# A change to a kernel

A Trainium2 kernel in raw Bass. Each change is traced through the code before it is run; then its result is given, and at the end why.

## The inputs

From the reference program:

~~~python
kernel_name = 'mk_adaln_d1_jaxref_r4_8d4f0b'
~~~

The reference program's inputs, by name, type and shape:

~~~text
L0_attn_x: float32 [8, 512, 256]
L0_attn_Wq: float32 [256, 256]
L0_attn_bq: float32 [256]
L0_attn_Wk: float32 [256, 256]
L0_attn_bk: float32 [256]
L0_attn_Wv: float32 [256, 256]
L0_attn_bv: float32 [256]
L0_attn_Wo: float32 [256, 256]
L0_attn_bo: float32 [256]
L0_ffn_weight: float32 [256, 256]
L0_ffn_bias: float32 [256]
L0_c: float32 [8, 256]
L0_wmod: float32 [256, 1536]
~~~

## The kernel

This version passes the check below. Parts that the changes do not touch are left out, as marked.

~~~python
from contextlib import ExitStack
import concourse.bass as bass
from concourse import mybir
ALU = mybir.AluOpType
ACT = mybir.ActivationFunctionType
F32 = mybir.dt.float32
F32R = mybir.dt.float32r
F8 = mybir.dt.float8e4
I32 = mybir.dt.int32
AX_X = mybir.AxisListType.X
P = 128
HEADS = 16
LN_EPS = 1e-5
BLOCK = 32
FP6_MAX = 7.5
MX_EPS = 1e-30
TO_E4M3 = 64.0
TIE_DOWN = -(2.0 ** -21) / TO_E4M3
def adaln_block(nc, x, wq, bq, wk, bk, wv, bv, wo, bo, wf, bf, cond, wmod, out):
    B, L, D = x.shape
    NT = L // P
    NC = D // P
    DH = D // HEADS
    HC = HEADS // NC
    INV_SCALE = 1.0 / float(DH) ** 0.5
    NB = D // BLOCK
    MODS = wmod.shape[1] // D
    assert P % DH == 0 and L == 512 and D == 256
    OFFS = [0]
    while 2 * max(OFFS[-1], 1) < L or OFFS[-1] == 0:
        OFFS.append(max(1, 2 * OFFS[-1]))
    NO = len(OFFS)
    assert NO == 10
    SLOT = [2 * (n % 4) + n // 4 for n in range(8)] + [8, 10]
    NS = 11
    REST = NS
    SLOTS = NS + 1
    SCOL = 192
    CHUNKS = SLOTS // 4
    QK_POOL = [3, 6, 7, 9]
    QK_DVE = [n for n in range(NO) if n not in QK_POOL]
    V_EARLY = 2
    V_AT, HT_AT, XDT_AT, FFN_AT, SUM_AT = [0, 0, 1, 2], 3, 7, [9, 9, 9, 10], [5, 6, 10]
    QK_AT = {0: [2], 1: [4], 2: [5], 3: [8]}
    QUANT_AT, DEQUANT_AT, RESULT_AT = 3, 5, 9
    PV_POOL = [0, 2, 4, 6, 8]
    PV_DVE = [n for n in range(NO) if n not in PV_POOL]
    ORDER = [0, 1, REST] + list(range(2, NO))
    SETS = [[0, 1, 2, 3], [4, 5, 6, 7], [8, 9]]
    GABO, GA, GB, GBBF, CB, SB = range(6)
    NROWS, NATT = 6, 2
    rows_dram = nc.dram_tensor("mod_rows", [B, NROWS, D], F32, kind="Internal")
    cols_dram = nc.dram_tensor("mod_cols", [B, P, 2 * NC], F32, kind="Internal")
    with ExitStack() as ctx:
        def sb(name, shape, dt=F32):
            return ctx.enter_context(nc.sbuf_tensor(name, shape, dt))
        def sem(name):
            return ctx.enter_context(nc.semaphore(name))
        ps01, ps23, ps45, ps67 = (ctx.enter_context(nc.psum_tensor(f"ps{i}", [P, 2, 512], F32)) for i in range(4))
        ident = sb("ident", [P, P])
# ... lines 61 to 102 left out
        stats2 = sb("stats2", [P, NT, 6])
# ... lines 104 to 122 left out
        x_res_b = sb("x_res_b", [P, NT, D])
        x1 = sb("x1", [P, NT, D])
        x1_b = sb("x1_b", [P, NT, D])
# ... lines 126 to 134 left out
        outb = sb("outb", [P, NT, D])
# ... lines 136 to 147 left out
        s_rowsa = sem("attention_rows_loaded")
        s_rowsf = sem("ffn_rows_loaded")
        s_xres = sem("x_res_loaded")
        s_out = sem("out_stored")
# ... lines 152 to 154 left out
        s_ln2 = sem("layer_norm2_dve_step")
# ... lines 156 to 181 left out
        s_acc0 = sem("acc_started")
        s_pv = sem("pv_product_done")
        s_pvadd = sem("pv_dve_step")
        s_pvpool = sem("pv_pool_added")
        s_o = sem("attention_out_ready")
        s_wog = sem("wo_gated")
        s_wfg = sem("wf_gated")
        s_xrb = sem("x_res_biased")
        s_yp = sem("y_in_psum")
        s_x1 = sem("x1_ready")
        s_x1b = sem("x1_biased")
        s_post = sem("post_dve_step")
        s_x1n = sem("x1_norm_ready")
        s_mod = sem("x1_norm_scaled")
        s_h2 = sem("h2_ready")
# ... lines 197 to 201 left out
        s_ffp = sem("ffn_in_psum")
        s_outb = sem("out_ready")
        CONST_SUM = 5 + 4 * NC
        CONST_BC = CONST_SUM + 3
        CONST_ALL = CONST_BC + NO - 1
        SETUP_COLS, SETUP_ROWS = 12, 19
        NLN1, NRS1, NLN2, NRS2 = 3, 2, 3, 2
        NPOST = 3
        NSM = 5
        TILE = [(t // 2, (t % 2) * D) for t in range(NT)]
        QK_N, QP_N, PV_N = len(QK_DVE), len(QK_POOL), NO
        PP_N, PD_N = len(PV_POOL), len(PV_DVE)
        def by_token(ps):
            return ps[:, :, :].rearrange("p k (t c) -> p (k t) c", c=D)
        def over(small, n):
            return small.unsqueeze(2).broadcast_to([small.shape[0], small.shape[1], n])
        def iterations(eng, step):
            step(-2, True, False, False, False)
            step(-1, True, True, False, False)
            step(0, True, True, True, False)
            step(1, True, True, True, True)
            with eng.Fori(2, B - 2) as b:
                step(b, True, True, True, True)
            step(B - 2, False, True, True, True)
            step(B - 1, False, False, True, True)
            step(B, False, False, False, True)
        def first(b):
            return isinstance(b, int) and b == 0
        block = ctx.enter_context(nc.Block())
        @block.sync
        def _(sp):
            sp.dma_start(cond_sb[:, :], cond).then_inc(s_small, 16)
            sp.dma_start(brow[:, 0, :], bo.partition_broadcast(B)).then_inc(s_small, 16)
            sp.dma_start(brow[:, 1, :], bf.partition_broadcast(B)).then_inc(s_small, 16)
            for i, v in enumerate((bq, bk, bv)):
                sp.dma_start(bias_rows[NC * i:NC * i + NC, :], v.rearrange("(c p) -> c p", p=P)).then_inc(s_small, 16)
            sp.dma_start(x_in[:, :, :], x[0].rearrange("(t p) c -> p t c", p=P)).then_inc(s_xin, 16)
            sp.dma_start(wmod_sb[:, :, :], wmod.rearrange("(k p) n -> p k n", p=P)).then_inc(s_wmod, 16)
            for i, v in enumerate((wq, wk, wv, wo, wf)):
                sp.dma_start(w_raw[:, i, :, :], v.rearrange("(c p) k -> p c k", p=P)).then_inc(s_wld, 16)
            sp.dma_start(x_res[:, :, :], x[0].rearrange("(t p) c -> p t c", p=P)).then_inc(s_xres, 16)
            sp.wait_ge(s_cset, SETUP_COLS)
            sp.dma_start(cols_dram.ap().rearrange("b p k -> p b k"), cols8[:, :, :]).then_inc(s_spill, 16)
            sp.wait_ge(s_cset, SETUP_ROWS)
            sp.dma_start(rows_dram.ap(), rows8[:, :, :]).then_inc(s_spill, 16)
            sp.wait_ge(s_spill, 32)
            sp.dma_start(cols[:, :], cols_dram.ap()[0]).then_inc(s_cols, 16)
            sp.dma_start(rows_att[:, :, :], rows_dram.ap()[0, 0:NATT].partition_broadcast(P)).then_inc(s_rowsa, 16)
            sp.dma_start(rows_ffn[:, :, :], rows_dram.ap()[0, NATT:].partition_broadcast(P)).then_inc(s_rowsf, 16)
            def loads(b):
                sp.wait_ge(s_xnorm, b)
                sp.dma_start(x_in[:, :, :], x[b].rearrange("(t p) c -> p t c", p=P)).then_inc(s_xin, 16)
            def col_loads(b):
                sp.wait_ge(s_hT, b)
                sp.dma_start(cols[:, :], cols_dram.ap()[b]).then_inc(s_cols, 16)
            def step(b, ahead, pre, post):
                if ahead:
                    loads(b + 3)
                if post:
                    sp.wait_ge(s_x1b, b)
                    sp.wait_ge(s_wfg, b)
                    sp.wait_ge(s_h2, b)
                    sp.dma_start(rows_ffn[:, :, :],
                                 rows_dram.ap()[b, NATT:].partition_broadcast(P)).then_inc(s_rowsf, 16)
                if ahead:
                    col_loads(b + 3)
                if post:
                    sp.wait_ge(s_outb, b)
                    sp.dma_start(out[b - 1].rearrange("(t p) c -> p t c", p=P), outb[:, :, :]).then_inc(s_out, 16)
                if pre:
                    sp.wait_ge(s_wog, b + 1)
                    sp.wait_ge(s_xrb, b + 1)
                    sp.dma_start(x_res[:, :, :], x[b + 1].rearrange("(t p) c -> p t c", p=P)).then_inc(s_xres, 16)
                    sp.dma_start(rows_att[:, :, :],
                                 rows_dram.ap()[b + 1, 0:NATT].partition_broadcast(P)).then_inc(s_rowsa, 16)
            for b in (1, 2):
                loads(b)
                col_loads(b)
            step(0, True, True, False)
            with sp.Fori(1, B - 3) as b:
                step(b, True, True, True)
            step(B - 3, False, True, True)
            step(B - 2, False, True, True)
            step(B - 1, False, False, True)
            sp.wait_ge(s_outb, B)
            sp.dma_start(out[B - 1].rearrange("(t p) c -> p t c", p=P), outb[:, :, :]).then_inc(s_out, 16)
            sp.wait_ge(s_out, 16 * B)
        @block.gpsimd
        def _(pool):
            nc.gpsimd.memset(ident[:, :], 0.0).then_inc(s_const, 1)
            pool.wait_ge(s_const, 1)
            nc.gpsimd.affine_select(out=ident[:, :], in_=ident[:, :], compare_op=ALU.not_equal, fill=1.0, base=0,
                                    pattern=[[-1, P]], channel_multiplier=1).then_inc(s_const, 1)
            nc.gpsimd.memset(tie[:, :], TIE_DOWN).then_inc(s_const, 1)
            nc.gpsimd.memset(minus_half[:, :], -0.5).then_inc(s_const, 1)
            nc.gpsimd.memset(sel_sum[:, :, :, :], 1.0).then_inc(s_const, 1)
            pool.wait_ge(s_const, 5)
            n = 5
            for half_ in range(2):
                for c in range(NC):
# ... lines 302 to 305 left out
                    n += 1
                    pool.wait_ge(s_const, n)
                    nc.gpsimd.affine_select(out=v, in_=v, compare_op=ALU.is_ge, fill=0.0, base=DH - 1 - DH * base,
                                            pattern=[[DH, 32]], channel_multiplier=-1).then_inc(s_const, 1)
# ... lines 310 to 312 left out
            for part in range(2):
                pool.wait_ge(s_const, CONST_SUM + 1 + part)
                v = sel_bc_f[:, :, :, :].rearrange("p s c (g k) -> p s (c g) k", k=DH)
                nc.gpsimd.affine_select(out=v, in_=v, compare_op=ALU.not_equal, fill=1.0, base=-16 * part,
                                        pattern=[[-32, 4], [-1, HEADS], [0, DH]],
                                        channel_multiplier=1).then_inc(s_const, 1)
            for n in range(1, NO):
                nc.gpsimd.memset(prod[:, n, :, 0:OFFS[n]], 0.0).then_inc(s_const, 1)
            def gate_projection(b):
                pool.wait_ge(s_rowsa, 16 * b + 16)
                if first(b):
                    pool.wait_ge(s_wTe, 5)
                else:
                    pool.wait_ge(s_yp, b)
                nc.gpsimd.tensor_tensor(wo_g[:, :, :], wT[:, 3, :, :],
                                        rows_att[:, GA:GA + 1, :].broadcast_to([P, NC, D]), ALU.mult).then_inc(s_wog, 1)
            def bias_x(b):
                pool.wait_ge(s_xres, 16 * b + 16)
                if not first(b):
                    pool.wait_ge(s_x1, b)
                nc.gpsimd.tensor_tensor(x_res_b[:, :, :], x_res[:, :, :],
                                        rows_att[:, GABO:GABO + 1, :].broadcast_to([P, NT, D]),
                                        ALU.add).then_inc(s_xrb, 1)
            def ffn_row(i):
                return rows_ffn[:, i - NATT:i - NATT + 1, :]
            def gate_ffn(b):
                if not first(b):
                    pool.wait_ge(s_ffp, b)
                nc.gpsimd.tensor_tensor(wf_g[:, :, :], wT[:, 4, :, :],
                                        ffn_row(GB).broadcast_to([P, NC, D]), ALU.mult).then_inc(s_wfg, 1)
            def rstd_before(b):
                pool.wait_ge(s_var1, b + 1)
                nc.gpsimd.tensor_tensor(rstd1[:, :], var1[:, :], minus_half[:, :], ALU.pow).then_inc(s_rs1, 1)
                pool.wait_ge(s_rs1, NRS1 * b + 1)
                nc.gpsimd.tensor_tensor(shift1[:, :], negmean1[:, :], rstd1[:, :], ALU.mult).then_inc(s_rs1, 1)
            def rstd_after(b):
                pool.wait_ge(s_var2, b + 1)
                nc.gpsimd.tensor_tensor(rstd2[:, :], var2[:, :], minus_half[:, :], ALU.pow).then_inc(s_rs2, 1)
                pool.wait_ge(s_rs2, NRS2 * b + 1)
                nc.gpsimd.tensor_tensor(shift2[:, :], negmean2[:, :], rstd2[:, :], ALU.mult).then_inc(s_rs2, 1)
            def qk_product(b, n):
                o = OFFS[n]
                if n == QK_POOL[0]:
                    pool.wait_ge(s_qk, 2 * NC * (b + 1))
                    if not first(b):
                        pool.wait_ge(s_sp, b)
                nc.gpsimd.tensor_tensor(prod[:, n, :, o:L], qT[:, :, o:L], kT[:, :, 0:L - o],
                                        ALU.mult).then_inc(s_prodp, 1)
            def bias_x1(b):
                pool.wait_ge(s_rowsf, 16 * b + 16)
                pool.wait_ge(s_x1, b + 1)
                nc.gpsimd.tensor_tensor(x1_b[:, :, :], x1[:, :, :], ffn_row(GBBF).broadcast_to([P, NT, D]),
                                        ALU.add).then_inc(s_x1b, 1)
            def modulate(b):
                pool.wait_ge(s_x1n, b + 1)
                nc.gpsimd.tensor_tensor(x1_norm[:, :, :], x1_norm[:, :, :], ffn_row(CB).broadcast_to([P, NT, D]),
                                        ALU.mult).then_inc(s_mod, 1)
                pool.wait_ge(s_mod, b + 1)
                nc.gpsimd.tensor_tensor(h2[:, :, :], x1_norm[:, :, :], ffn_row(SB).broadcast_to([P, NT, D]),
                                        ALU.add).then_inc(s_h2, 1)
            def pv_add(b, j):
                n = PV_POOL[j + 1]
                o = OFFS[n]
                pool.wait_ge(s_pv, PV_N * b + n + 1)
                if j:
                    pool.wait_ge(s_pvpool, (PP_N - 1) * b + j)
                nc.gpsimd.tensor_tensor(acc_pool[:, :, o:L], acc_pool[:, :, o:L], pv_pool[:, j % 2, :, o:L],
                                        ALU.add).then_inc(s_pvpool, 1)
            def step(b, norm, pre, main, post):
                if norm:
                    rstd_before(b + 2)
                if pre:
                    for n in QK_POOL[:-1]:
                        qk_product(b + 1, n)
                if post:
                    rstd_after(b - 1)
                    bias_x1(b - 1)
                    modulate(b - 1)
                    gate_ffn(b - 1)
                if main:
                    pv_add(b, 0)
                if pre:
                    qk_product(b + 1, QK_POOL[-1])
                if main:
                    pv_add(b, 1)
                    gate_projection(b)
                    pv_add(b, 2)
                    pv_add(b, 3)
                    bias_x(b)
            iterations(pool, step)
        @block.tensor
        def _(pe):
            pe.wait_ge(s_const, 3)
            pe.wait_ge(s_cset, 3)
            for k in range(NC):
                mm = nc.tensor.transpose(ps23[:, 0, B * k:B * k + B], silu[:, P * k:P * k + P], ident[0:B, 0:B])
            mm.then_inc(s_pset, 1)
            pe.wait_ge(s_aset, 2)
            pe.wait_ge(s_wmod, 16)
            for j, dst in enumerate((ps45[0:B, 0, :], ps45[0:B, 1, :], ps67[0:B, 0, :])):
                for k in range(NC):
                    mm = nc.tensor.matmul(dst, siluT[:, k, :], wmod_sb[:, k, 512 * j:512 * j + 512],
                                          start=(k == 0), stop=(k == NC - 1))
            mm.then_inc(s_pset, 1)
            pe.wait_ge(s_cset, 5)
            for j in range(2 * NC):
# ... lines 419 to 421 left out
            mm = nc.tensor.transpose(ps23[:, 1, 64:64 + 3 * NC], bias_rows[:, :], ident[0:3 * NC, 0:3 * NC])
            mm.then_inc(s_pset, 1)
            pe.wait_ge(s_wld, 80)
            for i in range(5):
# ... lines 426 to 432 left out
                for k in range(NC):
                    for c in range(NC):
                        mm = nc.tensor.transpose(ps[:, k, P * c:P * c + P], w_raw[:, i, c, P * k:P * k + P],
                                                 ident[:, :])
                mm.then_inc(s_pset, 1)
            def h_transposes(b):
                pe.wait_ge(s_xnorm, b + 1)
                if first(b):
                    pe.wait_ge(s_wTe, 5)
                else:
                    pe.wait_ge(s_vn, b)
                for t in range(NT):
                    for c in range(NC):
                        mm = nc.tensor.transpose(ps01[:, c, P * t:P * t + P], x_norm[:, t, P * c:P * c + P],
                                                 ident[:, :])
                mm.then_inc(s_hTp, 1)
            def qk(b, j):
                if j == 0:
# ... lines 451 to 459 left out
                for k in range(NC):
                    mm = nc.tensor.matmul(ps[:, j % NC, :], wT[:, j // NC, k, P * (j % NC):P * (j % NC) + P],
                                          hT[:, k, :], start=(k == 0), stop=(k == NC - 1))
                mm.then_inc(s_qkp, 1)
            def v_piece(b, piece):
                j, k = piece // NC, piece % NC
                if piece == 0:
                    pe.wait_ge(s_qk, 2 * NC * b + NC)
                mm = nc.tensor.matmul(ps01[:, j, :], wT[:, 2, k, P * j:P * j + P], hT[:, k, :],
                                      start=(k == 0), stop=(k == NC - 1))
                if piece == NC * NC - 1:
                    mm.then_inc(s_vp, 1)
            def head_sums(b, which, norm):
                pe.wait_ge(s_prod, QK_N * b + sum(n <= max(SETS[which]) for n in QK_DVE))
                pe.wait_ge(s_prodp, QP_N * b + sum(n <= max(SETS[which]) for n in QK_POOL))
                if which == 0:
                    if first(b):
# ... lines 477 to 487 left out
                if which == 2:
                    mm.then_inc(s_sp, 1)
            def scores_by_token(b, post):
                pe.wait_ge(s_s, 2 * b + 2)
                if post:
                    pe.wait_ge(s_outb, b - 1)
                for t in range(NT):
                    col = SCOL * (t % 2)
                    nc.tensor.transpose(ps23[:, t // 2, col:col + P], s_sb[:, P * t:P * t + P], ident[:, :])
                    mm = nc.tensor.transpose(ps23[:, t // 2, col + P:col + SCOL], s2_sb[:, P * t:P * t + P],
                                             ident[0:64, 0:64])
                mm.then_inc(s_T, 1)
            def weight_rows(b, post):
                pe.wait_ge(s_lo, b + 1)
                if post:
                    pe.wait_ge(s_x1, b)
                for j in range(CHUNKS):
                    dst = (ps45[:, 0, :], ps45[:, 1, :], ps67[:, 0, :])[j]
                    for t in range(NT):
                        mm = nc.tensor.transpose(
                            dst[:, P * t:P * t + P],
                            w_split[:, t, 4 * j:4 * j + 4, :, :].bitcast(F32).rearrange("p s a h -> p (s a h)"),
                            ident[:, :])
                    mm.then_inc(s_wrp, 1)
            def broadcast(b, k):
                s = REST if ORDER[k] == REST else SLOT[ORDER[k]]
                ps = (ps45, ps67)[k % 2]
                if k == 0 and first(b):
                    pe.wait_ge(s_selbc, 1)
                if k == 2 or k == 3:
                    pe.wait_ge(s_pv, PV_N * b + k - 1)
                if k == 4:
                    pe.wait_ge(s_acc0, b + 1)
                if k >= 5:
                    pe.wait_ge(s_pv, PV_N * b + k - 2)
                pe.wait_ge(s_wr, CHUNKS * b + max(s // 4 + 1, min(k + 2, CHUNKS)))
                for c in range(NC):
                    mm = nc.tensor.matmul(ps[:, c, :], sel_bc[:, s % 4, c, :], w_rows[:, s // 4, :],
                                          start=True, stop=True)
                mm.then_inc(s_bc, 1)
            def project(b):
                pe.wait_ge(s_o, b + 1)
                pe.wait_ge(s_wog, b + 1)
                for t, (k2, col) in enumerate(TILE):
                    for k in range(NC):
                        mm = nc.tensor.matmul(ps67[:, k2, col:col + D], acc[:, k, P * t:P * t + P], wo_g[:, k, :],
                                              start=(k == 0), stop=(k == NC - 1))
                mm.then_inc(s_yp, 1)
            def xd_transposes(b, pre):
                pe.wait_ge(s_xd, b + 1)
                if pre:
                    pe.wait_ge(s_qk, 2 * NC * (b + 3))
                for t in range(NT):
                    for c in range(NC):
                        mm = nc.tensor.transpose(ps23[:, c, P * t:P * t + P], xd[:, t, P * c:P * c + P], ident[:, :])
                mm.then_inc(s_xdTp, 1)
            def ffn(b, t):
                if t == 0:
                    pe.wait_ge(s_xdT, b + 1)
                    pe.wait_ge(s_wfg, b + 1)
                k2, col = TILE[t]
                for k in range(NC):
                    mm = nc.tensor.matmul(ps23[:, k2, col:col + D], xdT[:, k, P * t:P * t + P], wf_g[:, k, :],
                                          start=(k == 0), stop=(k == NC - 1))
                if t == NT - 1:
                    mm.then_inc(s_ffp, 1)
            def step(b, norm, pre, main, post):
                if pre:
                    for j in range(2 * NC):
                        qk(b + 1, j)
                if post:
                    project(b - 1)
                if pre:
                    for i in range(V_EARLY):
                        v_piece(b + 1, i)
                if main:
                    weight_rows(b, post)
                fill = [[] for _ in ORDER]
                if pre:
                    for i in range(V_EARLY, NC * NC):
                        fill[V_AT[i]] += [lambda i=i: v_piece(b + 1, i)]
                if norm:
                    fill[HT_AT] += [lambda: h_transposes(b + 2)]
                if post:
                    fill[XDT_AT] += [lambda: xd_transposes(b - 1, pre)]
                    for t in range(NT):
                        fill[FFN_AT[t]] += [lambda t=t: ffn(b - 1, t)]
                if pre:
                    for i in range(3):
                        fill[SUM_AT[i]] += [lambda i=i: head_sums(b + 1, i, norm)]
                    fill[NO] += [lambda: scores_by_token(b + 1, post)]
                for k in range(len(ORDER)):
                    if main:
                        broadcast(b, k)
                    for f in fill[k]:
                        f()
            iterations(pe, step)
        def evacuate_qk(act, b, j):
            act.wait_ge(s_qkp, 2 * NC * b + j + 1)
            if j == 0 and first(b):
                act.wait_ge(s_cset, SETUP_COLS)
            nc.scalar.activation((qT, kT)[j // NC][:, j % NC, :], (ps01, ps23)[j // NC][:, j % NC, :], ACT.Identity,
                                 bias=bias_cols[:, j:j + 1]).then_inc(s_qk, 1)
        def evacuate_v(act, b):
            if not first(b):
                act.wait_ge(s_acc0, b)
            act.wait_ge(s_vp, b + 1)
            for c in range(NC):
                ins = nc.scalar.activation(v_next[:, c, :], ps01[:, c, :], ACT.Identity,
                                           bias=bias_cols[:, 2 * NC + c:2 * NC + c + 1],
                                           accum_out=v_sum[:, c:c + 1])
            ins.then_inc(s_vn, 1)
        @block.scalar
        def _(act):
# ... lines 602 to 604 left out
            nc.scalar.activation(siluT[:, :, :], ps23[:, 0, 0:NC * B].rearrange("p (k b) -> p k b", b=B),
                                 ACT.Copy).then_inc(s_aset, 1)
            for i in range(5):
                act.wait_ge(s_pset, 4 + i)
                ps = (ps01, ps67)[i % 2]
                nc.scalar.activation(wT[:, i, :, :], ps[:, :, 0:D], ACT.Copy).then_inc(s_wTe, 1)
                if i == 0:
                    act.wait_ge(s_const, CONST_BC)
                    nc.scalar.activation(sel_bc[:, :, :, :], sel_bc_f[:, :, :, :], ACT.Copy).then_inc(s_selbc, 1)
            def norm(src, dst, rstd, shift, done):
                for t in range(NT):
                    ins = nc.scalar.activation(dst[:, t, :], src[:, t, :], ACT.Identity,
                                               scale=rstd[:, t:t + 1], bias=shift[:, t:t + 1])
                ins.then_inc(done, 1)
            def statistics_before(b):
                act.wait_ge(s_xin, 16 * b + 16)
                if not first(b):
                    act.wait_ge(s_hTp, b)
                for t in range(NT):
                    ins = nc.scalar.activation(x_norm[:, t, :], x_in[:, t, :], ACT.Identity,
                                               accum_out=sum1[:, t:t + 1])
                ins.then_inc(s_ln1, 1)
                act.wait_ge(s_ln1, NLN1 * b + 1)
                nc.scalar.activation(negmean1[:, :], sum1[:, :], ACT.Copy, scale=-1.0 / D).then_inc(s_ln1, 1)
                act.wait_ge(s_ln1, NLN1 * b + 2)
                for t in range(NT):
                    ins = nc.scalar.activation(x_norm[:, t, :], x_in[:, t, :], ACT.Square, bias=negmean1[:, t:t + 1],
                                               accum_out=sq1[:, t:t + 1])
                ins.then_inc(s_ln1, 1)
                act.wait_ge(s_ln1, NLN1 * b + 3)
                nc.scalar.activation(var1[:, :], sq1[:, :], ACT.Copy, scale=1.0 / D, bias=LN_EPS).then_inc(s_var1, 1)
            def norm_before(b):
                act.wait_ge(s_rs1, NRS1 * (b + 1))
                norm(x_in, x_norm, rstd1, shift1, s_xnorm)
            def norm_after(b):
                act.wait_ge(s_rs2, NRS2 * (b + 1))
                if not first(b):
                    act.wait_ge(s_h2, b)
                norm(x1, x1_norm, rstd2, shift2, s_x1n)
            def h_modulated(b):
                act.wait_ge(s_hTp, b + 1)
                act.wait_ge(s_cols, 16 * b + 16)
                if not first(b):
                    act.wait_ge(s_vp, b)
                for c in range(NC):
                    ins = nc.scalar.activation(hT[:, c, :], ps01[:, c, :], ACT.Identity,
                                               scale=cols[:, NC + c:NC + c + 1], bias=cols[:, c:c + 1])
                ins.then_inc(s_hT, 1)
            def step(b, norm, pre, main, post):
                if norm:
                    statistics_before(b + 2)
                if main:
                    act.wait_ge(s_sp, b + 1)
                    nc.scalar.activation(s_sb[:, :], ps01[:, 0, :], ACT.Copy).then_inc(s_s, 1)
                    nc.scalar.activation(s2_sb[:, :], ps01[0:64, 1, :], ACT.Copy).then_inc(s_s, 1)
                    act.wait_ge(s_vn, b + 1)
                    if not first(b):
                        act.wait_ge(s_pv, PV_N * b)
                    nc.scalar.activation(vT[:, :, :], v_next[:, :, :], ACT.Copy).then_inc(s_v, 1)
                    act.wait_ge(s_max, b + 1)
                    nc.scalar.activation(em[:, :, :], mx0[:, :, :], ACT.Exp, scale=-INV_SCALE).then_inc(s_em, 1)
                    act.wait_ge(s_d, b + 1)
                    nc.scalar.activation(e[:, :, :, :], d[:, :, :, :], ACT.Exp, scale=INV_SCALE).then_inc(s_e, 1)
                if pre:
                    for j in range(2 * NC):
                        evacuate_qk(act, b + 1, j)
                if main:
                    act.wait_ge(s_w, b + 1)
                    nc.scalar.activation(w_split[:, :, :, 0, :], w[:, :, :, :], ACT.Copy).then_inc(s_hi, 1)
                if norm:
                    norm_before(b + 2)
                if main:
                    for j in range(CHUNKS):
                        act.wait_ge(s_wrp, CHUNKS * b + j + 1)
                        src = (ps45[:, 0, :], ps45[:, 1, :], ps67[:, 0, :])[j]
                        nc.scalar.activation(w_rows[:, j, :], src, ACT.Copy).then_inc(s_wr, 1)
                if post:
                    norm_after(b - 1)
                if main:
                    act.wait_ge(s_bc, (NO + 1) * b + ORDER.index(REST) + 1)
                    for c in range(NC):
                        ins = nc.scalar.activation(acc[:, c, :], ps45[:, c, :], ACT.Copy, scale=v_sum[:, c:c + 1])
                    ins.then_inc(s_acc0, 1)
                if pre:
                    evacuate_v(act, b + 1)
                if norm:
                    h_modulated(b + 2)
                if post:
                    act.wait_ge(s_const, 3)
                    act.wait_ge(s_z, b)
                    nc.scalar.activation(q8[:, :], zq[:, :], ACT.Identity, bias=tie[:, 0:1],
                                         saturate=False).then_inc(s_q8, 1)
                    act.wait_ge(s_xdTp, b)
                    for c in range(NC):
                        ins = nc.scalar.activation(xdT[:, c, :], ps23[:, c, :], ACT.Copy)
                    ins.then_inc(s_xdT, 1)
            iterations(act, step)
        @block.vector
        def _(dve):
            def chain(s, per, b):
                k = [0]
                def link(ins):
                    k[0] += 1
                    ins.then_inc(s, 1)
                    dve.wait_ge(s, per * b + k[0])
                return link, k
            link, k = chain(s_cset, 0, 0)
            dve.wait_ge(s_aset, 1)
# ... lines 713 to 737 left out
            for i, m in enumerate((2, 5)):
                nc.vector.tensor_scalar(sgn[:, i, :], mod[:, m, :], 0.0, 2.0, ALU.is_ge, ALU.mult)
                link(nc.vector.tensor_scalar(mag[:, i, :], mod[:, m, :], -1.0, None, ALU.mult))
                link(nc.vector.scalar_tensor_tensor(out=mag[:, i, :], in0=mod[:, m, :], scalar=0.25,
                                                    in1=mag[:, i, :], op0=ALU.max, op1=ALU.max))
            nc.vector.tensor_scalar(rows8[:, CB, :], mod[:, 4, :], 1.0, None, ALU.add)
            link(nc.vector.tensor_copy(rows8[:, SB, :], mod[:, 3, :]))
            link(nc.vector.scalar_tensor_tensor(out=rows8[:, GA:GB + 1, :], in0=sgn[:, :, :], scalar=-1.0,
                                                in1=mag[:, :, :], op0=ALU.add, op1=ALU.mult))
            link(nc.vector.tensor_tensor(rows8[:, GABO:GBBF + 1:GBBF - GABO, :], rows8[:, GA:GB + 1, :], brow[:, :, :], ALU.mult))
            assert k[0] == SETUP_ROWS
            def variance_after(b):
                link, k = chain(s_ln2, NLN2, b)
                dve.wait_ge(s_x1, b + 1)
                for t in range(NT):
                    nc.vector.bn_stats(stats2[:, t, :], x1[:, t, :])
                link(nc.vector.engine_nop())
                nc.vector.tensor_tensor(mean2[:, :], stats2[:, :, 1], stats2[:, :, 4], ALU.add)
                nc.vector.tensor_tensor(diff2[:, :], stats2[:, :, 1], stats2[:, :, 4], ALU.subtract)
                link(nc.vector.tensor_tensor(var2[:, :], stats2[:, :, 2], stats2[:, :, 5], ALU.add))
                nc.vector.tensor_scalar(negmean2[:, :], mean2[:, :], -0.5, None, ALU.mult)
                nc.vector.tensor_scalar(var2[:, :], var2[:, :], 1.0 / D, LN_EPS, ALU.mult, ALU.add)
                link(nc.vector.scalar_tensor_tensor(out=diff2[:, :], in0=diff2[:, :], scalar=0.25, in1=diff2[:, :],
                                                    op0=ALU.mult, op1=ALU.mult))
                nc.vector.tensor_tensor(var2[:, :], var2[:, :], diff2[:, :], ALU.add).then_inc(s_var2, 1)
                assert k[0] == NLN2
            def qk_product(b, n):
                if n == QK_DVE[0]:
                    dve.wait_ge(s_qk, 2 * NC * (b + 1))
                    if not first(b):
                        dve.wait_ge(s_sp, b)
                o = OFFS[n]
                nc.vector.tensor_tensor(prod[:, n, :, o:L], qT[:, :, o:L], kT[:, :, 0:L - o],
                                        ALU.mult).then_inc(s_prod, 1)
            def residual(b):
                dve.wait_ge(s_yp, b + 1)
                dve.wait_ge(s_xrb, b + 1)
                if not first(b):
                    dve.wait_ge(s_x1b, b)
                nc.vector.tensor_tensor(x1[:, :, :], by_token(ps67), x_res_b[:, :, :], ALU.add).then_inc(s_x1, 1)
            def block_maxima(b):
                dve.wait_ge(s_h2, b + 1)
                nc.vector.tensor_reduce(amax[:, :], h2[:, :, :].rearrange("p t (g k) -> p (t g) k", k=BLOCK), AX_X,
                                        ALU.max, apply_absolute_value=True).then_inc(s_post, 1)
            def quantise(b):
                link, k = chain(s_post, NPOST, b)
                k[0] = 1
                dve.wait_ge(s_post, NPOST * b + 1)
                link(nc.vector.tensor_scalar(mx_scale[:, :], amax[:, :], TO_E4M3 / FP6_MAX, TO_E4M3 * MX_EPS,
                                             ALU.mult, ALU.max))
                link(nc.vector.reciprocal(mx_inv[:, :], mx_scale[:, :]))
                assert k[0] == NPOST
                if not first(b):
                    dve.wait_ge(s_xdTp, b)
                nc.vector.tensor_tensor(zq[:, :].rearrange("p (g k) -> p g k", k=BLOCK),
                                        h2[:, :, :].rearrange("p t (g k) -> p (t g) k", k=BLOCK),
                                        over(mx_inv[:, :], BLOCK), ALU.mult).then_inc(s_z, 1)
            def dequantise(b):
                dve.wait_ge(s_const, 1)
                dve.wait_ge(s_q8, b + 1)
                nc.vector.tensor_tensor(xd[:, :, :].rearrange("p t (g k) -> p (t g) k", k=BLOCK),
                                        q8[:, :].rearrange("p (g k) -> p g k", k=BLOCK),
                                        over(mx_scale[:, :], BLOCK), ALU.mult).then_inc(s_xd, 1)
            def result(b):
                dve.wait_ge(s_ffp, b + 1)
                dve.wait_ge(s_x1b, b + 1)
                if not first(b):
                    dve.wait_ge(s_out, 16 * b)
                nc.vector.tensor_tensor(outb[:, :, :], by_token(ps23), x1_b[:, :, :], ALU.add).then_inc(s_outb, 1)
            def scores_view(k2, order):
                v = ps23[:, k2, 0:2 * SCOL].rearrange("p (t s h) -> p t s h", t=2, h=HEADS)[:, :, 0:NS, :]
                return v.rearrange(f"p t s h -> {order}")
            def softmax_max(b):
                link, k = chain(s_sm, NSM, b)
                dve.wait_ge(s_T, b + 1)
                for k2 in range(2):
                    ins = nc.vector.tensor_reduce(mx[:, 2 * k2:2 * k2 + 2, :], scores_view(k2, "p t h s"), AX_X,
                                                  ALU.max)
                link(ins)
                nc.vector.tensor_scalar(mx0[:, :, :], mx[:, :, :], 0.0, None, ALU.max).then_inc(s_max, 1)
                dve.wait_ge(s_max, b + 1)
                for k2 in range(2):
                    ins = nc.vector.tensor_tensor(
                        d[:, 2 * k2:2 * k2 + 2, :, :], scores_view(k2, "p t s h"),
                        mx0[:, 2 * k2:2 * k2 + 2, :].unsqueeze(2).broadcast_to([P, 2, NS, HEADS]), ALU.subtract)
                ins.then_inc(s_d, 1)
            def per_head(v, n):
                return v[:, :, :].unsqueeze(2).broadcast_to([P, NT, n, HEADS])
            def softmax_weights(b):
                link, k = chain(s_sm, NSM, b)
                k[0] = 1
                dve.wait_ge(s_em, b + 1)
                dve.wait_ge(s_e, b + 1)
                link(nc.vector.tensor_tensor(w[:, :, 0:NS, :], e[:, :, :, :], per_head(em, NS), ALU.subtract))
                link(nc.vector.tensor_reduce(z_sum[:, :, :], w[:, :, 0:NS, :].rearrange("p t s h -> p t h s"), AX_X,
                                             ALU.add))
                link(nc.vector.scalar_tensor_tensor(out=z_all[:, :, :], in0=em[:, :, :], scalar=float(L),
                                                    in1=z_sum[:, :, :], op0=ALU.mult, op1=ALU.add))
                link(nc.vector.reciprocal(z_inv[:, :, :], z_all[:, :, :]))
                nc.vector.tensor_tensor(w[:, :, REST, :], em[:, :, :], z_inv[:, :, :], ALU.mult)
                nc.vector.tensor_tensor(w[:, :, 0:NS, :], w[:, :, 0:NS, :], per_head(z_inv, NS),
                                        ALU.mult).then_inc(s_w, 1)
                assert k[0] == NSM
            def softmax_low(b):
                dve.wait_ge(s_hi, b + 1)
                nc.vector.tensor_tensor(w_split[:, :, :, 1, :], w[:, :, :, :],
                                        w_split[:, :, :, 0, :].bitcast(F32), ALU.subtract).then_inc(s_lo, 1)
            def pv(b, between):
                link, k = chain(s_pvadd, PD_N, b)
                jp = 0
                for n in range(NO):
                    o = OFFS[n]
                    k_pos = ORDER.index(n)
                    ps = (ps45, ps67)[k_pos % 2]
                    dve.wait_ge(s_bc, (NO + 1) * b + k_pos + 1)
                    if n == 0:
                        dve.wait_ge(s_v, b + 1)
                        dst = acc_pool
                        if not first(b):
                            dve.wait_ge(s_o, b)
                    elif n in PV_POOL:
                        dst = pv_pool[:, jp % 2]
                        if jp >= 2:
                            dve.wait_ge(s_pvpool, (PP_N - 1) * b + jp - 1)
                        jp += 1
                    else:
                        dst = pv_dve
                    dst = dst[:, :, :]
                    nc.vector.tensor_tensor(dst[:, :, o:L], ps[:, :, o:L], vT[:, :, 0:L - o],
                                            ALU.mult).then_inc(s_pv, 1)
                    between(n)
                    if n in PV_DVE:
                        if n == PV_DVE[0]:
                            dve.wait_ge(s_acc0, b + 1)
                        dve.wait_ge(s_pv, PV_N * b + n + 1)
                        link(nc.vector.tensor_tensor(acc[:, :, o:L], acc[:, :, o:L], pv_dve[:, :, o:L], ALU.add))
                dve.wait_ge(s_pvpool, (PP_N - 1) * (b + 1))
                nc.vector.tensor_tensor(acc[:, :, :], acc[:, :, :], acc_pool[:, :, :], ALU.add).then_inc(s_o, 1)
            def step(b, norm, pre, main, post):
                def between(n):
                    if pre:
                        for m in QK_AT.get(n, []):
                            qk_product(b + 1, m)
                    if post and n == QUANT_AT:
                        block_maxima(b - 1)
                        quantise(b - 1)
                    if post and n == DEQUANT_AT:
                        dequantise(b - 1)
                    if post and n == RESULT_AT:
                        result(b - 1)
                if main:
                    softmax_max(b)
                    softmax_weights(b)
                if pre:
                    qk_product(b + 1, QK_DVE[0])
                if main:
                    softmax_low(b)
                if pre:
                    qk_product(b + 1, QK_DVE[1])
                if post:
                    residual(b - 1)
                    variance_after(b - 1)
                if main:
                    pv(b, between)
                else:
                    for n in range(NO):
                        between(n)
            iterations(dve, step)
_INS = ["L0_attn_x", "L0_attn_Wq", "L0_attn_bq", "L0_attn_Wk", "L0_attn_bk", "L0_attn_Wv", "L0_attn_bv", "L0_attn_Wo",
        "L0_attn_bo", "L0_ffn_weight", "L0_ffn_bias", "L0_c", "L0_wmod"]
def kernel(**inputs):
# ... lines 909 to 913 left out
    for name in _INS:
        a = np.ascontiguousarray(inputs[name])
        arrays[f"in_{name}"] = a
        args.append(nc.dram_tensor(f"in_{name}", a.shape, mybir.dt.from_np(a.dtype), kind="ExternalInput").ap())
    out = nc.dram_tensor("out_x", arrays["in_L0_attn_x"].shape, F32, kind="ExternalOutput").ap()
# ... lines 919 to 922 left out
~~~

## The check

Each version is built for the chip and then run in the instruction-level simulator with its race detector on. The run must end, and the outputs must be finite and agree with the reference within bounds. A version can fail by a data race, a semaphore race, a deadlock, NaN or inf, wrong values, a read of memory that it has not written, or a refusal by the build. The simulator fills memory that was never written with NaN and refuses most reads of bytes that still belong to an earlier tile. The race detector takes semaphore waits and drains, with what follows from them, as order. Queue order serves between TensorE's matmuls and transposes, except in the row-tile case below; on another engine it does not order a compute instruction's write after an earlier compute instruction's read, whatever the distance. It also counts as data races, when nothing orders them, two engines on one PSUM bank and 32-partition quadrant, reads included; two matmuls from different row tiles of one tiling mode into one bank and quadrant; and two Pool instructions in which different Q7 cores both read or both write the same 16 partitions, the cores being counted from each operand's start partition. A wait on an engine's compute instruction covers its earlier compute instructions. Most reads of SBUF or PSUM bytes last written under another tensor's name are refused, padding included.

## Change 1, to the kernel above

~~~diff
--- before.py
+++ after.py
@@ -42,7 +42,7 @@
     V_EARLY = 2
     V_AT, HT_AT, XDT_AT, FFN_AT, SUM_AT = [0, 0, 1, 2], 3, 7, [9, 9, 9, 10], [5, 6, 10]
     QK_AT = {0: [2], 1: [4], 2: [5], 3: [8]}
-    QUANT_AT, DEQUANT_AT, RESULT_AT = 3, 5, 9
+    QUANT_AT, DEQUANT_AT = 3, 5
     PV_POOL = [0, 2, 4, 6, 8]
     PV_DVE = [n for n in range(NO) if n not in PV_POOL]
     ORDER = [0, 1, REST] + list(range(2, NO))
@@ -187,7 +187,8 @@
         s_wog = sem("wo_gated")
         s_wfg = sem("wf_gated")
         s_xrb = sem("x_res_biased")
-        s_yp = sem("y_in_psum")
+        s_xrp = sem("x_res_in_psum")
+        s_yp = sem("x1_in_psum")
         s_x1 = sem("x1_ready")
         s_x1b = sem("x1_biased")
         s_post = sem("post_dve_step")
@@ -319,7 +320,6 @@
             for n in range(1, NO):
                 nc.gpsimd.memset(prod[:, n, :, 0:OFFS[n]], 0.0).then_inc(s_const, 1)
             def gate_projection(b):
-                pool.wait_ge(s_rowsa, 16 * b + 16)
                 if first(b):
                     pool.wait_ge(s_wTe, 5)
                 else:
@@ -327,9 +327,10 @@
                 nc.gpsimd.tensor_tensor(wo_g[:, :, :], wT[:, 3, :, :],
                                         rows_att[:, GA:GA + 1, :].broadcast_to([P, NC, D]), ALU.mult).then_inc(s_wog, 1)
             def bias_x(b):
+                pool.wait_ge(s_rowsa, 16 * b + 16)
                 pool.wait_ge(s_xres, 16 * b + 16)
                 if not first(b):
-                    pool.wait_ge(s_x1, b)
+                    pool.wait_ge(s_xrp, b)
                 nc.gpsimd.tensor_tensor(x_res_b[:, :, :], x_res[:, :, :],
                                         rows_att[:, GABO:GABO + 1, :].broadcast_to([P, NT, D]),
                                         ALU.add).then_inc(s_xrb, 1)
@@ -379,10 +380,15 @@
                 nc.gpsimd.tensor_tensor(acc_pool[:, :, o:L], acc_pool[:, :, o:L], pv_pool[:, j % 2, :, o:L],
                                         ALU.add).then_inc(s_pvpool, 1)
             def step(b, norm, pre, main, post):
+                if main:
+                    bias_x(b)
+                if pre:
+                    for n in QK_POOL[:1]:
+                        qk_product(b + 1, n)
                 if norm:
                     rstd_before(b + 2)
                 if pre:
-                    for n in QK_POOL[:-1]:
+                    for n in QK_POOL[1:-1]:
                         qk_product(b + 1, n)
                 if post:
                     rstd_after(b - 1)
@@ -398,7 +404,6 @@
                     gate_projection(b)
                     pv_add(b, 2)
                     pv_add(b, 3)
-                    bias_x(b)
             iterations(pool, step)
         @block.tensor
         def _(pe):
@@ -499,9 +504,10 @@
                 mm.then_inc(s_T, 1)
             def weight_rows(b, post):
                 pe.wait_ge(s_lo, b + 1)
-                if post:
-                    pe.wait_ge(s_x1, b)
                 for j in range(CHUNKS):
+                    if j == 2 and post:
+                        pe.wait_ge(s_x1, b)
+                        pe.wait_ge(s_ln2, NLN2 * (b - 1) + 1)
                     dst = (ps45[:, 0, :], ps45[:, 1, :], ps67[:, 0, :])[j]
                     for t in range(NT):
                         mm = nc.tensor.transpose(
@@ -525,13 +531,23 @@
                     mm = nc.tensor.matmul(ps[:, c, :], sel_bc[:, s % 4, c, :], w_rows[:, s // 4, :],
                                           start=True, stop=True)
                 mm.then_inc(s_bc, 1)
+            def add_rows(ps, rows_in):
+                for k2 in range(2):
+                    mm = nc.tensor.matmul(ps[:, k2, :].rearrange("p (t c) -> p t c", c=D), ident[:, :],
+                                          rows_in[:, 2 * k2:2 * k2 + 2, :], start=True, stop=False,
+                                          skip_group_check=True)
+                return mm
+            def residual(b):
+                pe.wait_ge(s_xrb, b + 1)
+                pe.wait_ge(s_pv, PV_N * b + ORDER[NO - 1] + 1)
+                add_rows(ps67, x_res_b).then_inc(s_xrp, 1)
             def project(b):
                 pe.wait_ge(s_o, b + 1)
                 pe.wait_ge(s_wog, b + 1)
                 for t, (k2, col) in enumerate(TILE):
                     for k in range(NC):
                         mm = nc.tensor.matmul(ps67[:, k2, col:col + D], acc[:, k, P * t:P * t + P], wo_g[:, k, :],
-                                              start=(k == 0), stop=(k == NC - 1))
+                                              start=False, stop=(k == NC - 1), skip_group_check=True)
                 mm.then_inc(s_yp, 1)
             def xd_transposes(b, pre):
                 pe.wait_ge(s_xd, b + 1)
@@ -545,10 +561,12 @@
                 if t == 0:
                     pe.wait_ge(s_xdT, b + 1)
                     pe.wait_ge(s_wfg, b + 1)
+                    pe.wait_ge(s_x1b, b + 1)
+                    add_rows(ps23, x1_b)
                 k2, col = TILE[t]
                 for k in range(NC):
                     mm = nc.tensor.matmul(ps23[:, k2, col:col + D], xdT[:, k, P * t:P * t + P], wf_g[:, k, :],
-                                          start=(k == 0), stop=(k == NC - 1))
+                                          start=False, stop=(k == NC - 1), skip_group_check=True)
                 if t == NT - 1:
                     mm.then_inc(s_ffp, 1)
             def step(b, norm, pre, main, post):
@@ -581,6 +599,8 @@
                         broadcast(b, k)
                     for f in fill[k]:
                         f()
+                if main:
+                    residual(b)
             iterations(pe, step)
         def evacuate_qk(act, b, j):
             act.wait_ge(s_qkp, 2 * NC * b + j + 1)
@@ -636,7 +656,18 @@
             def norm_before(b):
                 act.wait_ge(s_rs1, NRS1 * (b + 1))
                 norm(x_in, x_norm, rstd1, shift1, s_xnorm)
+            def evacuate_x1(b):
+                act.wait_ge(s_yp, b + 1)
+                if not first(b):
+                    act.wait_ge(s_x1b, b)
+                nc.scalar.activation(x1[:, :, :], by_token(ps67), ACT.Copy).then_inc(s_x1, 1)
+            def result(b):
+                act.wait_ge(s_ffp, b + 1)
+                if not first(b):
+                    act.wait_ge(s_out, 16 * b)
+                nc.scalar.activation(outb[:, :, :], by_token(ps23), ACT.Copy).then_inc(s_outb, 1)
             def norm_after(b):
+                act.wait_ge(s_x1, b + 1)
                 act.wait_ge(s_rs2, NRS2 * (b + 1))
                 if not first(b):
                     act.wait_ge(s_h2, b)
@@ -651,8 +682,6 @@
                                                scale=cols[:, NC + c:NC + c + 1], bias=cols[:, c:c + 1])
                 ins.then_inc(s_hT, 1)
             def step(b, norm, pre, main, post):
-                if norm:
-                    statistics_before(b + 2)
                 if main:
                     act.wait_ge(s_sp, b + 1)
                     nc.scalar.activation(s_sb[:, :], ps01[:, 0, :], ACT.Copy).then_inc(s_s, 1)
@@ -671,8 +700,10 @@
                 if main:
                     act.wait_ge(s_w, b + 1)
                     nc.scalar.activation(w_split[:, :, :, 0, :], w[:, :, :, :], ACT.Copy).then_inc(s_hi, 1)
+                if post:
+                    evacuate_x1(b - 1)
                 if norm:
-                    norm_before(b + 2)
+                    statistics_before(b + 2)
                 if main:
                     for j in range(CHUNKS):
                         act.wait_ge(s_wrp, CHUNKS * b + j + 1)
@@ -688,6 +719,7 @@
                 if pre:
                     evacuate_v(act, b + 1)
                 if norm:
+                    norm_before(b + 2)
                     h_modulated(b + 2)
                 if post:
                     act.wait_ge(s_const, 3)
@@ -698,6 +730,7 @@
                     for c in range(NC):
                         ins = nc.scalar.activation(xdT[:, c, :], ps23[:, c, :], ACT.Copy)
                     ins.then_inc(s_xdT, 1)
+                    result(b - 1)
             iterations(act, step)
         @block.vector
         def _(dve):
@@ -748,9 +781,9 @@
             assert k[0] == SETUP_ROWS
             def variance_after(b):
                 link, k = chain(s_ln2, NLN2, b)
-                dve.wait_ge(s_x1, b + 1)
+                dve.wait_ge(s_yp, b + 1)
                 for t in range(NT):
-                    nc.vector.bn_stats(stats2[:, t, :], x1[:, t, :])
+                    nc.vector.bn_stats(stats2[:, t, :], by_token(ps67)[:, t, :])
                 link(nc.vector.engine_nop())
                 nc.vector.tensor_tensor(mean2[:, :], stats2[:, :, 1], stats2[:, :, 4], ALU.add)
                 nc.vector.tensor_tensor(diff2[:, :], stats2[:, :, 1], stats2[:, :, 4], ALU.subtract)
@@ -769,12 +802,6 @@
                 o = OFFS[n]
                 nc.vector.tensor_tensor(prod[:, n, :, o:L], qT[:, :, o:L], kT[:, :, 0:L - o],
                                         ALU.mult).then_inc(s_prod, 1)
-            def residual(b):
-                dve.wait_ge(s_yp, b + 1)
-                dve.wait_ge(s_xrb, b + 1)
-                if not first(b):
-                    dve.wait_ge(s_x1b, b)
-                nc.vector.tensor_tensor(x1[:, :, :], by_token(ps67), x_res_b[:, :, :], ALU.add).then_inc(s_x1, 1)
             def block_maxima(b):
                 dve.wait_ge(s_h2, b + 1)
                 nc.vector.tensor_reduce(amax[:, :], h2[:, :, :].rearrange("p t (g k) -> p (t g) k", k=BLOCK), AX_X,
@@ -798,12 +825,6 @@
                 nc.vector.tensor_tensor(xd[:, :, :].rearrange("p t (g k) -> p (t g) k", k=BLOCK),
                                         q8[:, :].rearrange("p (g k) -> p g k", k=BLOCK),
                                         over(mx_scale[:, :], BLOCK), ALU.mult).then_inc(s_xd, 1)
-            def result(b):
-                dve.wait_ge(s_ffp, b + 1)
-                dve.wait_ge(s_x1b, b + 1)
-                if not first(b):
-                    dve.wait_ge(s_out, 16 * b)
-                nc.vector.tensor_tensor(outb[:, :, :], by_token(ps23), x1_b[:, :, :], ALU.add).then_inc(s_outb, 1)
             def scores_view(k2, order):
                 v = ps23[:, k2, 0:2 * SCOL].rearrange("p (t s h) -> p t s h", t=2, h=HEADS)[:, :, 0:NS, :]
                 return v.rearrange(f"p t s h -> {order}")
@@ -883,8 +904,6 @@
                         quantise(b - 1)
                     if post and n == DEQUANT_AT:
                         dequantise(b - 1)
-                    if post and n == RESULT_AT:
-                        result(b - 1)
                 if main:
                     softmax_max(b)
                     softmax_weights(b)
@@ -895,7 +914,6 @@
                 if pre:
                     qk_product(b + 1, QK_DVE[1])
                 if post:
-                    residual(b - 1)
                     variance_after(b - 1)
                 if main:
                     pv(b, between)
~~~

### Trace

**Step 1. Hunks.**
1. `RESULT_AT` is dropped.
2. New semaphore `s_xrp`; `s_yp` gets a new label.
3. Pool: the `s_rowsa` wait moves from `gate_projection` to `bias_x`; `bias_x` waits on `s_xrp` instead of `s_x1`.
4. Pool `step`: `bias_x(b)` comes first, then one `qk_product`, then `rstd_before`.
5. PE `weight_rows`: the waits on `s_x1` and `s_ln2` stand before chunk `j == 2` (ps67 bank 0).
6. PE `add_rows` and `residual` seed ps67 with `x_res_b`; `project` uses `start=False`.
7. PE `ffn` seeds ps23 with `x1_b`, then uses `start=False`.
8. PE `step` ends with `residual(b)`.
9. ACT gains `evacuate_x1` (ps67 to `x1`) and `result` (ps23 to `outb`); `norm_after` waits on `s_x1`.
10. ACT `step`: `statistics_before` and `norm_before` move later.
11. DVE `variance_after` waits on `s_yp` and reads ps67.
12. DVE `residual` and `result` are removed with their waits on `s_yp`, `s_xrb`, `s_x1b`, `s_ffp` and `s_out`.

**Step 2. Operands.** With L = 512, D = 256, NT = 4 and NC = 2, `add_rows` writes `ps[:, k2, :]` as [128, 2, 256] fp32. That is 512 values, one bank, contiguous. The stationary operand is `ident` (F32, SBUF) and the moving one is [128, 2, 256] from SBUF. The allocations of `x_res_b` and `x1_b` are F32 by default. Reads of PSUM by ScalarE and VectorE are allowed, and `bn_stats` takes one PSUM input. The allocations of `acc`, `wo_g` and `xdT` are left out, as are parts of `qk`, `head_sums` and `kernel`. No printed operand breaks an engine rule.

**Step 3. Does the build order let the pipeline start?** The steps are traced from -2.
- Step -2 (norm only): ACT runs `statistics_before(0)`, giving `s_var1` = 1. Pool runs `rstd_before(0)`, giving `s_rs1` = 2. ACT runs `norm_before(0)`, giving `s_xnorm` = 1. PE runs `h_transposes(0)`, giving `s_hTp` = 1, and ACT's `h_modulated(0)` follows.
- Step -1: Pool `qk_product(0, 3)` waits `s_qk >= 4`. ACT's `evacuate_qk(0)` now comes before `statistics_before(1)`, so that count arrives, and `rstd_before(1)` comes after. PE `h_transposes(1)` at fill 3 waits `s_xnorm >= 2` and `s_vn >= 1`. ACT reaches `evacuate_v(0)`, which needs `s_vp >= 1` from the piece at fill 2, and then `norm_before(1)`. Both are met.
- Step 0: Pool `bias_x(0)` waits `s_rowsa >= 16` and `s_xres >= 16`, both from the setup DMAs. PE `broadcast(0, 4)` sits behind `h_transposes(2)`, which needs `norm_before(2)`. Before it ACT needs `s_bc >= 3` and `s_vp >= 2`, both produced before fill 3. Pool `rstd_before(2)` needs `s_var1 >= 3` and its own `s_rs1` link, and `qk_product(1, 3)` ahead of it needs `s_qk >= 8` and `s_sp >= 1`; no cycle forms.
- Step 1: `bias_x(1)` waits `s_xrp >= 1` (end of PE step 0) and `s_xres >= 32`. SP issues that load in its step 0 after `s_wog >= 1` and `s_xrb >= 1`, and `loads(3)` ahead of it needs `s_xnorm >= 3` from ACT step 0. All of these are available.

No printed wait in the first four steps is unsatisfiable.

**Step 4. Seeding ps67.** `ORDER` = [0, 1, 11, 2, ..., 9], so `ORDER[9]` = 8 and `residual(b)` waits `s_pv >= 10b + 9`. The product for n = 8 has `k_pos` 9 and reads ps67; n = 9 has `k_pos` 10 and reads ps45. The last DVE reader of ps67 is therefore covered. `start=True` on each bank clears the written-bits and sets them on all 512 columns. In the next step the printed `qk` matmuls precede `project(b - 1)`; their target is chosen in left-out lines, and `evacuate_qk` reads ps01 and ps23. With nothing else printed writing ps67 in between, `project` accumulates onto the seed. The Trainium skill, page "PSUM — Partial Sum Buffer", names an identity matmul with `first_mm` as the way to seed a nonzero value. This use matches it.

**Step 5. `x_res_b` and `rows_att`.** `bias_x(1)` overwrites `x_res_b` after `s_xrp >= 1`, which sits on the last `add_rows` matmul, so the read is finished. `gate_projection(b)` lost its `s_rowsa` wait, but `bias_x(b)` makes that wait earlier on the same Pool stream. SP reloads `rows_att` only after `s_wog >= b + 1` and `s_xrb >= b + 1`, which covers both readers.

**Step 6. Readers of ps67 after `project`.** Take step 1, the first with `post`, so `b - 1` = 0. PE ends `project(0)` with `mm.then_inc(s_yp, 1)`, giving `s_yp` = 1.
- ACT `evacuate_x1(0)`: `act.wait_ge(s_yp, b + 1)`, then `activation(x1[:, :, :], by_token(ps67), ACT.Copy)`. This reads both banks of ps67 on all 128 partitions. For b = 0 it has no further wait.
- DVE `variance_after(0)`: `dve.wait_ge(s_yp, b + 1)`, then `bn_stats(stats2[:, t, :], by_token(ps67)[:, t, :])` for t = 0 to 3. Tokens 0 and 1 lie in bank 0 and tokens 2 and 3 in bank 1, all 128 partitions.

Is the ACT read ordered before the DVE reads? DVE's waits in step 1 before `bn_stats` are `s_T`, `s_max`, `s_em`, `s_e`, the `s_sm` links, `s_qk`, `s_sp`, `s_hi` and `s_yp`. The latest ACT instruction among these is the `w_split` copy that increments `s_hi`. In ACT's `step` it stands directly before `evacuate_x1(b - 1)`. A wait on an engine's compute instruction covers its earlier compute instructions, not later ones. The old line `dve.wait_ge(s_x1, b + 1)` was replaced by the `s_yp` wait, so DVE does not learn before `bn_stats` that the copy finished.

Is the DVE read ordered before the ACT read? ACT's waits before the copy are `s_sp`, `s_vn`, `s_pv`, `s_max`, `s_d`, `s_qkp`, `s_w` and `s_yp`. The latest DVE instruction among these increments `s_w` in `softmax_weights(1)`, which precedes `variance_after(0)`. `s_ln2` is waited on only by DVE and by PE `weight_rows`. A path through the left-out waits of `qk` cannot add order, because `qk(2, j)` precedes `project(0)` on PE, and `bn_stats` follows `project(0)`.

Both reads hang on the same event, `s_yp` = 1, and neither follows the other. The check counts two engines on one PSUM bank and quadrant as a data race, reads included. The Trainium skill's PSUM page reports the ScalarE-read with VectorE-read pairing as a collision on the chip too. The same pair recurs at every later step: in step 5 both wait `s_yp >= 5`, and the extra `s_x1b >= 4` concerns Pool only. This is a race on ps67.

**Step 7. Overwriting ps67.** `weight_rows(1)` chunk 2 waits `s_x1 >= 1` and `s_ln2 >= 1`. The first `s_ln2` link is the `engine_nop` after the four `bn_stats`, and a wait on it covers them under the check's rule. Broadcasts into ps67 follow on PE. Chunks 0 and 1 write ps45 after `s_lo >= 2`, which DVE raises after `pv(0)`, and `project(0)` waited `s_o >= 1`.

**Step 8. `x1` and ps23.** `evacuate_x1(1)` overwrites `x1` after `s_x1b >= 1`. The other reader, `norm_after(0)` on ACT, is covered through `s_x1n`, `s_h2`, `s_xd`, `s_ffp` and ACT's wait in `result(0)`. `ffn(0, 0)` seeds ps23 after `s_xdT >= 1` and `s_x1b >= 1`. Tiles 0 to 3 accumulate with only broadcasts into ps45 between them, plus the `head_sums` pieces only afterwards at fill 10. `result(0)` waits `s_ffp >= 1`. `scores_by_token(2)` waits `s_outb >= 1`, now raised by ACT, and `s_s`. In the last step, `result(B - 1)` brings `s_outb` to B for the final store.

**Step 9. Weighing.** The moved waits on Pool and PE close, and no deadlock appears before step 1 reaches `project(0)`. The unordered ScalarE and VectorE reads of ps67 are present on every schedule from batch 0 onward. A refusal by the build would come earlier, but no printed line supports one. The forecast is a data race, a PSUM bank conflict between `evacuate_x1` and `bn_stats`.

Verdict before the run: it fails with a data race (chance of passing: 4 in 100).

### Result

The version failed with a data race.

~~~text
PsumBankConflict: PSUM bank conflict (core 0): Activation READ(ps3) and the earlier DVE READ(ps3) both use PSUM bank 6, partitions 0-31, and nothing orders them: the earlier instruction is DVE instruction #80 and engine Activation is only synchronized with DVE instructions through #75.
Prior Instruction I-1967 : DVE BNStats out=[dt.float32@stats2_set+6:[[24, 128], [1, 6]]] in=[dt.float32@ps3_set+256:[[1024, 128], [1, 256]]] 
Current Instruction I-1513 : ACT Activation wait:S[x1_in_psum]>=1 out=[dt.float32@x1_set:[[1024, 128], [1, 1024]]] in=[dt.float32@ps3_set:[[1024, 128], [1, 1024]], 0, 1, 0] func=ActivationFunctionType.Copy  update:S[x1_ready]++1
~~~

## Trying a fix

Step 6 found this fault: ACT I-1513 is the ps67 copy of `evacuate_x1(0)`, DVE I-1967 (#80) the `bn_stats` for t = 1, bank 6. ACT knows DVE only through #75. The copy must follow the `s_ln2` link after all four `bn_stats`, which keeps DVE's early start on `s_yp`.

~~~diff
--- before.py
+++ after.py
@@ -661,4 +661,5 @@
                 if not first(b):
                     act.wait_ge(s_x1b, b)
+                act.wait_ge(s_ln2, NLN2 * b + 1)
                 nc.scalar.activation(x1[:, :, :], by_token(ps67), ACT.Copy).then_inc(s_x1, 1)
             def result(b):
~~~

Each batch adds three to `s_ln2`, so `NLN2 * b + 1` is the link behind all four `bn_stats` reads. DVE reaches them through `s_hi`, `s_qk` and `s_yp`, none of which needs `evacuate_x1(b)`, so no cycle forms. PE already makes the same wait, and the chained links order later increments after the counted one. The remaining risk is a second fault behind left-out lines or in the seeded accumulation. Chance of passing: 88 in 100.

The patched version passed the check.

The run confirms that the `s_ln2` wait orders the two reads of ps67 and that no second fault appears; it was not run on a chip. The patch cures the fault. It gives up the overlap of the `x1` copy with `bn_stats`. "The copy must follow" is too strong: DVE waiting on `s_x1` would order them too. The `s_ln2` wait in `weight_rows` is now redundant, since `s_x1` implies it. The passing run tests no hunk alone.

## Why change 1 failed

The check and the Trainium skill ("PSUM — Partial Sum Buffer") agree on the rule: two engines must not use one PSUM bank and quadrant unordered, even when both only read. In the kernel before the change only DVE's `residual` read ps67 here, and `bn_stats` read `x1`. The skill page reports that overlapping reads of this kind raise `PSUM_COLLISION` and mostly return wrong data, so on a chip the `x1` copy and the statistics could come out wrong where the two reads overlap (not run there).

The trace in hindsight. Step 6 decided it, and its reasoning holds. Step 8 is false in "the `head_sums` pieces only afterwards at fill 10": `SUM_AT` = [5, 6, 10], so two pieces run before the seeding at fill 9. Its words on the broadcasts hold: the one at k = 10, into ps45, separates `ffn` tiles 2 and 3. Step 8 named no target for `head_sums`, which is left out, as is the target of `qk` in Step 4. The result settles the build doubt of Steps 2 and 9: the kernel built and ran. The patched version passed, so the check found no second fault behind the first.

To carry over. When a change makes two engines use one PSUM bank and quadrant, even if both only read, check that one access is ordered behind the other, by a wait on its increment or on that of a later compute instruction of its engine, through a chain of other waits, or by drains with what follows from them; two waits on the same producer count order neither reader against the other.
